# Low part of the A weights built by negated copy plus accumulating DMA, and new PSUM homes for the second tile's convolution and the third tile's turned operands

A Trainium2 kernel in raw Bass, reviewed for correctness before it was run.

## The reference

~~~python
import numpy as np
import jax
import jax.numpy as jnp
def _softmax(x, axis=-1):
    return jax.nn.softmax(x, axis=axis)
def _gelu(x):
    return jax.nn.gelu(x, approximate=True)
def _silu(x):
    return jax.nn.silu(x)
def _sigmoid(x):
    return jax.nn.sigmoid(x)
def _layernorm(x, axis=-1, eps=1e-05):
    m = jnp.mean(x, axis=axis, keepdims=True)
    v = jnp.var(x, axis=axis, keepdims=True)
    return (x - m) / jnp.sqrt(v + eps)
def _scatter_add(tgt, idx, src, axis=0):
    return tgt.at[idx].add(src)
def _segment_sum(src, seg, n):
    return jax.ops.segment_sum(src, seg, n)
kernel_name = 'mk_adaln_ffn_d1_seqx_r4_9f8172'
def setup_inputs(seed: int=0):
    np.random.seed(seed)
    _w = jnp.asarray
    def _rec_inputs():
        import jax
        import jax.numpy as jnp
        _rk = jax.random.key(seed)
        x = -0.0003929 + 0.9999 * jax.random.normal(jax.random.fold_in(_rk, 1), (64, 64, 1024), jnp.float32)
        _lenS = 64 - jax.random.randint(jax.random.fold_in(_rk, 7), (64,), 0, max(1, 64 // 4) + 1, jnp.int32)
        _lenS2 = 64 - jax.random.randint(jax.random.fold_in(_rk, 8), (64,), 0, max(1, 64 // 4) + 1, jnp.int32)
        itok_B_8_3872 = jax.random.randint(jax.random.fold_in(_rk, 11), (64,), 8, 3873, jnp.int32)
        return (x, itok_B_8_3872)
    x, itok_B_8_3872 = _rec_inputs()
    def _L0_cond_setup():
        import math
        import jax, jax.numpy as jnp
        import numpy as np
        H, N, B, L = (64, 64, 16, 1024)
        DT_MIN, DT_MAX = (0.001, 0.1)
        def _get_kernel(log_dt, C, log_A_real, A_imag, length):
            Cc = C[..., 0] + 1j * C[..., 1]
            dt = jnp.exp(log_dt)
            A = -jnp.exp(log_A_real) + 1j * A_imag
            dtA = A * dt[:, None]
            P = dtA[:, :, None] * jnp.arange(length, dtype=jnp.float32)
            Cs = Cc * (jnp.exp(dtA) - 1.0) / A
            K = 2.0 * jnp.einsum('hn,hnl->hl', Cs, jnp.exp(P)).real
            return K
        key = jax.random.key(seed)
        ks = jax.random.split(key, 6)
        u = jax.random.normal(ks[0], (B, H, L), dtype=jnp.float32)
        length = jax.random.randint(ks[1], (B,), 0, L)
        log_dt = jax.random.uniform(ks[2], (H,), dtype=jnp.float32) * (math.log(DT_MAX) - math.log(DT_MIN)) + math.log(DT_MIN)
        C = jax.random.normal(ks[3], (H, N, 2), dtype=jnp.float32)
        log_A_real = jnp.log(0.5 * jnp.ones((H, N), dtype=jnp.float32))
        A_imag = math.pi * jnp.broadcast_to(jnp.arange(N, dtype=jnp.float32), (H, N))
        D = jax.random.normal(ks[4], (H,), dtype=jnp.float32)
        return {'u': u, 'length': length, 'log_dt': log_dt, 'C': C, 'log_A_real': log_A_real, 'A_imag': A_imag, 'D': D}
    _L0_cond_all = _L0_cond_setup()
    _L0_cond_in = {k: v for k, v in _L0_cond_all.items() if k in ('log_dt', 'C', 'log_A_real', 'A_imag', 'D')}
    del _L0_cond_all
    def _L0_ffn_setup():
        import jax, jax.numpy as jnp
        import numpy as np
        BATCH, SEQ, D = (2, 512, 1024)
        K, TOPK, RANK = (64, 16, 16)
        ALPHA = 32.0
        SCALING = ALPHA / RANK
        key = jax.random.key(seed)
        k1, k2, k3, k4 = jax.random.split(key, 4)
        x = jax.random.normal(k1, (BATCH, SEQ, D), dtype=jnp.float32)
        A = jax.random.normal(k2, (K, RANK, D), dtype=jnp.float32) * 0.02
        B = jax.random.normal(k3, (K, D, RANK), dtype=jnp.float32) * 0.02
        Wr = jax.random.normal(k4, (K, D), dtype=jnp.float32) * 0.02
        return {'x': x, 'A': A, 'B': B, 'Wr': Wr}
    _L0_ffn_all = _L0_ffn_setup()
    _L0_ffn_in = {k: v for k, v in _L0_ffn_all.items() if k in ('A', 'B', 'Wr')}
    del _L0_ffn_all
    return {'x': x, 'itok_B_8_3872': itok_B_8_3872, 'L0_cond_log_dt': _L0_cond_in['log_dt'], 'L0_cond_C': _L0_cond_in['C'], 'L0_cond_log_A_real': _L0_cond_in['log_A_real'], 'L0_cond_A_imag': _L0_cond_in['A_imag'], 'L0_cond_D': _L0_cond_in['D'], 'L0_ffn_A': _L0_ffn_in['A'], 'L0_ffn_B': _L0_ffn_in['B'], 'L0_ffn_Wr': _L0_ffn_in['Wr']}
def reference(x, itok_B_8_3872, L0_cond_log_dt, L0_cond_C, L0_cond_log_A_real, L0_cond_A_imag, L0_cond_D, L0_ffn_A, L0_ffn_B, L0_ffn_Wr):
    import jax
    import jax.numpy as jnp
    def _L0_cond_ref(u, length, log_dt, C, log_A_real, A_imag, D):
        import math
        import jax, jax.numpy as jnp
        import numpy as np
        H, N, B, L = (64, 64, 16, 1024)
        DT_MIN, DT_MAX = (0.001, 0.1)
        def _get_kernel(log_dt, C, log_A_real, A_imag, length):
            Cc = C[..., 0] + 1j * C[..., 1]
            dt = jnp.exp(log_dt)
            A = -jnp.exp(log_A_real) + 1j * A_imag
            dtA = A * dt[:, None]
            P = dtA[:, :, None] * jnp.arange(length, dtype=jnp.float32)
            Cs = Cc * (jnp.exp(dtA) - 1.0) / A
            K = 2.0 * jnp.einsum('hn,hnl->hl', Cs, jnp.exp(P)).real
            return K
        Bq, Hq, Lq = u.shape
        mask = (jnp.arange(Lq) < length[:, None]).astype(u.dtype)
        u_m = u * mask[:, None, :]
        kernel = _get_kernel(log_dt, C, log_A_real, A_imag, Lq)
        n = 2 * Lq
        k_f = jnp.fft.rfft(kernel, n=n)
        u_f = jnp.fft.rfft(u_m, n=n)
        y = jnp.fft.irfft(u_f * k_f, n=n)[..., :Lq]
        y = y + u_m * D[:, None]
        return y * mask[:, None, :]
    def _L0_ffn_ref(x, A, B, Wr):
        import jax, jax.numpy as jnp
        import numpy as np
        BATCH, SEQ, D = (2, 512, 1024)
        K, TOPK, RANK = (64, 16, 16)
        ALPHA = 32.0
        SCALING = ALPHA / RANK
        prefix = x.shape[:-1]
        xf = x.reshape(-1, x.shape[-1])
        N = xf.shape[0]
        scores = xf @ Wr.T
        top_vals, top_idx = jax.lax.top_k(scores, TOPK)
        gates = jax.nn.softmax(top_vals, axis=-1)
        G = jnp.zeros((N, K), xf.dtype).at[jnp.arange(N)[:, None], top_idx].set(gates)
        h = jnp.einsum('nd,krd->nkr', xf, A)
        out = jnp.einsum('nkr,kdr->nd', h * G[:, :, None], B)
        return (out * SCALING).reshape(*prefix, -1)
    x = x + _L0_ffn_ref(_L0_cond_ref(x, itok_B_8_3872, L0_cond_log_dt, L0_cond_C, L0_cond_log_A_real, L0_cond_A_imag, L0_cond_D), L0_ffn_A, L0_ffn_B, L0_ffn_Wr)
    return x
_drawn_inputs = setup_inputs
def setup_inputs(seed=0):
    import zlib
    import numpy as np
    out = dict(_drawn_inputs(seed))
    spreads = {'L0_cond_log_A_real': (-0.6931471824645996, 0.2)}
    factors = {}
    for name, (base, spread) in spreads.items():
        noise = np.random.default_rng([zlib.crc32(name.encode()), seed]).standard_normal(out[name].shape)
        drawn = base * np.exp(spread * noise) if base else spread * noise
        out[name] = jnp.asarray(drawn.astype(out[name].dtype))
    for name, factor in factors.items():
        out[name] = (out[name] * factor).astype(out[name].dtype)
    return out
~~~

## The kernel before

This version passed the check below.

Parts that the change does not touch are left out, as marked.

~~~python
from contextlib import ExitStack
import concourse.bass as bass
from concourse import mybir
P = 128
B, H, L = 64, 64, 1024
N = 64
E, R = 64, 16
D = L
ER = E * R
HT = P // B
TILES = H // HT
NC = L // P
NE = ER // P
EW = ER + E
HALF = 512
TOPK = 16
SCALING = 32.0 / 16
W = P + 2
FED = NC - 1
MIDDLE = 4
NS = FED * B
QUAD, PAIR = 32, 16
SWAP = [(i + PAIR) % QUAD for i in range(QUAD)]
PAD = P - 1
EXACT = 2
KROW = 2 * P
NEG = -3.0e38
# ... lines 28 to 31 left out
ALU = mybir.AluOpType
ACT = mybir.ActivationFunctionType
ROUND = 12582912.0
# ... lines 35 to 38 left out
TWO_PI, PI = 6.2831850, 3.1415925
def build(nc, xt, x, length, parameters, a_t, b_t, wr_t, out):
# ... lines 41 to 49 left out
    moved = nc.dram_tensor("moved", (P, ER), F32, kind="Internal").ap()
    row_at = nc.dram_tensor("row_at", (HT, KROW), F32, kind="Internal").ap()
    weights_at = nc.dram_tensor("weights_at", (H, P), F32, kind="Internal").ap()
    moved_in = nc.dram_tensor("moved_in", (P, HT * P), F32, kind="Internal").ap()
    with ExitStack() as ctx:
        def sb(name, shape, dt=F32, where=ctx):
            return where.enter_context(nc.sbuf_tensor(name, shape, dt))
        def ps(name, shape):
            return ctx.enter_context(nc.psum_tensor(name, shape, F32))
        def sem(name):
            return ctx.enter_context(nc.semaphore(name))
# ... lines 61 to 130 left out
        H_PARTS = [(turn_ps[:, 0, 0:EW - 768], 768, EW - 768, ER - 768),
                   (h_ps[:, 1, 0:384], 384, 384, 384), (h_ps[:, 0, 0:384], 0, 384, 384)]
        scores = turn_ps[:, 0, ER - 768:EW - 768]
        in_ps = h_ps[:, 0, 0:HT * P].rearrange("p (h s) -> p h s", h=HT)
        k_ps = h_ps[:, 1, 0:HT * P].rearrange("p (h s) -> p h s", h=HT)
        in_ps_1 = out_ps[:, 0, 0:HT * P].rearrange("p (h s) -> p h s", h=HT)
        k_ps_1 = out_ps[:, 1, 0:HT * P].rearrange("p (h s) -> p h s", h=HT)
        conv_0 = [out_ps[:, n, :].rearrange("p (h c b) -> p h c b", h=HT, b=B) for n in range(2)]
        first_conv = turn_ps[:, 1, 0:HT * B].rearrange("p (h b) -> p h b", h=HT)
        x_last = xt_in[:, :, :].rearrange("p h n -> p (h n)")
        ENDS = [(out_ps[:, 0, :], slice(0, HALF)), (out_ps[:, 1, 0:HALF // 2], slice(HALF, HALF + HALF // 2)),
                (h_ps[:, 0, 0:HALF // 2], slice(HALF + HALF // 2, D))]
        HALVES = [(out_ps[:, half, :], slice(half * HALF, (half + 1) * HALF)) for half in range(2)]
        s_par, s_len, s_xt, s_x, s_out, s_t = (sem(n) for n in ("s_par", "s_len", "s_xt", "s_x", "s_out", "s_t"))
        s_w = [sem(f"s_w{i}") for i in range(1 + NC + NE)]
        s_iota, s_ident, s_calc, s_zeroed = sem("s_iota"), sem("s_ident"), sem("s_calc"), sem("s_zeroed")
        s_minus, s_rest_ps, s_blo, s_conv0, s_ym0 = (sem(n) for n in ("s_minus", "s_rest_ps", "s_blo", "s_conv0", "s_ym0"))
        s_mask, s_rates, s_tanh, s_turns, s_sins, s_far, s_farwave = (
            sem(n) for n in ("s_mask", "s_rates", "s_tanh", "s_turns", "s_sins", "s_far", "s_farwave"))
        s_whi, s_wlo = sem("s_whi"), sem("s_wlo")
        s_theta, s_whole, s_args, s_sine, s_decay, s_powers, s_other, s_raw = (
            sem(n) for n in ("s_theta", "s_whole", "s_args", "s_sine", "s_decay", "s_powers", "s_other", "s_raw"))
        s_ohi, s_olo, s_turned, s_inhi, s_inlo, s_kps, s_kcopy, s_kdone = (
            sem(n) for n in ("s_ohi", "s_olo", "s_turned", "s_inhi", "s_inlo", "s_kps", "s_kcopy", "s_kdone"))
        s_thi, s_tlo, s_xhi, s_xlo, s_near = (sem(n) for n in ("s_thi", "s_tlo", "s_xhi", "s_xlo", "s_near"))
        s_fed, s_first, s_swap, s_part, s_state, s_zhi, s_zlo = (
            sem(n) for n in ("s_fed", "s_first", "s_swap", "s_part", "s_state", "s_zhi", "s_zlo"))
# ... lines 158 to 170 left out
        FIRST_B = len(loads)
        loads += [(b_t[:, c, :], b_in[:, c, :], b_hi[:, c, :], b_lo[:, c, :]) for c in range(NE)]
        EARLY = [FIRST_B + c for c in (4, 5)]
        MIDST = [FIRST_B + c for c in (6, 7, 3, 2, 1, 0)]
        LATE = list(range(FIRST_B))
        REST_PS = [[turn_ps[:, 0, :], turn_ps[:, 1, :]], [out_ps[:, 0, :], h_ps[:, 0, :]]]
        HIGH = EARLY + MIDST + LATE
        LAGGED = EXACT + 1
        LOOP, END = LAGGED + 1, TILES - 3
        JM = P // QUAD
        TURNED = LAGGED + 3
        HELPED = LAGGED + 1
# ... lines 183 to 314 left out
        def _(pool):
            pool.iota(row_i[:, :], pattern=[[0, 1]], base=0, channel_multiplier=1).then_inc(s_iota, 1)
            pool.iota(grid_i[:, :], pattern=[[1, W]], base=0, channel_multiplier=0).then_inc(s_iota, 1)
            pool.iota(pos_i[:, :], pattern=[[P, NC]], base=0, channel_multiplier=1).then_inc(s_iota, 1)
            pool.memset(ident[:, :], 0.0).then_inc(s_ident, 1)
            pool.wait_ge(s_ident, 1)
            pool.affine_select(out=ident[:, :], in_=ident[:, :], compare_op=ALU.not_equal, fill=1.0,
                               base=0, pattern=[[-1, P]], channel_multiplier=1).then_inc(s_ident, 1)
            pool.memset(minus_f[:, :], 0.0).then_inc(s_minus, 1)
            pool.wait_ge(s_minus, 1)
            pool.affine_select(out=minus_f[:, :], in_=minus_f[:, :], compare_op=ALU.not_equal, fill=-1.0,
                               base=0, pattern=[[-1, P]], channel_multiplier=1).then_inc(s_minus, 1)
            pool.memset(k_sb[:, :, :], 0.0).then_inc(s_zeroed, 1)
            pool.memset(k_col[:, :], 0.0).then_inc(s_kclear, 1)
            pool.memset(first_skips, 0.0).then_inc(s_skips, 1)
            pool.dma_start(len_i[:, :], length.partition_broadcast(P)).then_inc(s_len, 16)
            pool.wait_ge(s_turns, 1)
            pool.wait_ge(s_powers, 1)
            pool.tensor_scalar(far_turn[:, 1, :], turns[:, :], float(P), None, ALU.mult).then_inc(s_away_turn, 1)
            pool.wait_ge(s_away_turn, 1)
            pool.tensor_scalar(far_turn[:, 0, :], far_turn[:, 1, :], 0.25, None, ALU.add).then_inc(s_away_turn, 1)
            pool.wait_ge(s_away_turn, 2)
            pool.tensor_scalar(far_sin[:, :, :], far_turn[:, :, :], ROUND, ROUND, ALU.add, ALU.subtract).then_inc(s_away_turn, 1)
            pool.wait_ge(s_kdone, 1)
            for i in range(HT):
                for block, source in first_rows(i, range(JM // 2, JM)):
                    pool.dma_start(block, source).then_inc(s_tpool[i], 16)
        @block.scalar
        def _(act):
            def split_weights(i):
                act.wait_ge(s_w[i], 16)
                _, arrived, hi, _ = loads[i]
                act.activation(hi, arrived, ACT.Copy).then_inc(s_whi, 1)
            def low_weights(n, half):
                act.wait_ge(s_rest_ps, 2 * n + half + 1)
                _, _, _, lo = loads[EARLY[n]]
                act.activation(lo[:, half * HALF:(half + 1) * HALF], REST_PS[n][half], ACT.Copy).then_inc(s_blo, 1)
            def theta(t):
                if not (isinstance(t, int) and t == 0):
                    act.wait_ge(s_sine, t)
                for i in range(HT):
                    turn = turns[:, bass.ds(HT * t + i, 1)]
                    act.activation(args[:, i, 0, :], grid[:, :], ACT.Identity, scale=turn, bias=phase_own[:, :]).then_inc(s_theta, 1)
                    act.activation(args[:, i, 1, :], grid[:, :], ACT.Identity, scale=turn, bias=phase_other[:, :]).then_inc(s_theta, 1)
            def sines(t):
                act.wait_ge(s_args, t + 1)
                act.activation(turned[:, :, :, :], args[:, :, :, :], ACT.Sin, scale=TWO_PI).then_inc(s_sine, 1)
            def decays(t):
                if not (isinstance(t, int) and t == 0):
                    act.wait_ge(s_powers, t)
                for i in range(HT):
                    act.activation(decay[:, i, :], grid[:, :], ACT.Exp, scale=rates[:, bass.ds(HT * t + i, 1)]).then_inc(s_decay, 1)
            def first_copies(t):
                if t <= EXACT:
                    act.wait_ge(s_conv, HT * t)
                else:
                    act.wait_ge(s_zlo, t - EXACT)
                for i in range(HT):
                    act.wait_ge(s_fed, HT * t + i + 1)
                    act.activation(z[:, 0, i, :], conv_ps[i][:, 0:B], ACT.Copy).then_inc(s_first, 1)
            def other_products(t):
                act.wait_ge(s_powers, t + 1)
                if t <= EXACT:
                    act.wait_ge(s_conv, HT * t)
                    act.wait_ge(s_kps, t)
                else:
                    act.wait_ge(s_olo, t - EXACT)
                for i in range(HT):
                    act.activation(out_raw[:, i, :], powers[:, i, 1, :], ACT.Copy, scale=beta[:, HT * t + i:HT * t + i + 1]).then_inc(s_other, 1)
            def high_out(t):
                act.wait_ge(s_raw, HT * t + HT)
                act.wait_ge(s_conv, HT * t)
                act.activation(o_hi[:, :, :], out_raw[:, :, :], ACT.Copy).then_inc(s_ohi, 1)
            def high_moved_in(t):
                act.wait_ge(s_inback, JM * 16 * (t + 1 - TURNED))
                act.wait_ge(s_fed, HT * t)
                act.activation(in_hi[:, :, :].rearrange("p h (q x) -> p h q x", q=JM),
                               square_in[:, :].rearrange("p (q h x) -> p h q x", q=JM, h=HT), ACT.Copy).then_inc(s_inhi, 1)
            def high_in(t):
                act.wait_ge(s_turned, t + 1)
                act.activation(in_hi[:, :, :], in_ps, ACT.Copy).then_inc(s_inhi, 1)
            def whole_in(t, source):
                act.wait_ge(s_turned, t + 1)
                act.activation(in_whole[:, :, :], source, ACT.Copy).then_inc(s_inhi, 1)
            def copy_k(t, source=k_ps):
                act.wait_ge(s_kps, t + 1)
                if isinstance(t, int) and t == 1:
                    for i in range(HT):
                        act.wait_ge(s_t0[i], JM // 2 * 16)
                        act.wait_ge(s_tpool[i], JM // 2 * 16)
                else:
                    act.wait_ge(s_t, HT * 16 * (t - 1))
                act.activation(k_sb[:, :, PAD:PAD + P], source, ACT.Copy).then_inc(s_kcopy, 1)
            def high_near(t):
                act.wait_ge(s_t, HT * 16 * t)
                act.activation(t_hi[:, :, :], t_lo[:, :, :].bitcast(F32), ACT.Copy).then_inc(s_thi, 1)
            def high_z(t):
                act.wait_ge(s_state, HT * (FED - 1) * (t + 1))
                act.activation(z_hi[:, :, :, :], z[:, :, :, :], ACT.Copy).then_inc(s_zhi, 1)
            def high_x(t):
                act.wait_ge(s_xt, 16 * t + 16)
                act.wait_ge(s_near, t)
                act.activation(xt_hi[:, :, :], xt_in[:, :, :], ACT.Copy).then_inc(s_xhi, 1)
            def high_y(t, i):
                act.wait_ge(s_ym, HT * t + i + 1)
                act.activation(y_hi[:, :, i * B:(i + 1) * B], y_m[:, :, i * B:(i + 1) * B], ACT.Copy).then_inc(s_yhi, 1)
# ... lines 421 to 458 left out
            def high_squares(t):
                act.wait_ge(s_back, JM * 16 * (t + 1 - LAGGED))
                act.wait_ge(s_down, 2 * t)
                act.activation(g_hi[:, :, :].rearrange("p c (q x) -> p c q x", q=JM),
                               square_sb[:, :].rearrange("p (q c x) -> p c q x", q=JM, c=NE), ACT.Copy).then_inc(s_ghi, 2)
            def tables(t):
                sines(t)
                decays(t)
                theta(t + 1)
            def first_step():
# ... lines 469 to 476 left out
                for n in range(2):
                    if n == 1:
                        for i in LATE[2:5]:
                            split_weights(i)
                    high_turned(0, n, 0, g_hi)
                decays(2)
                sines(2)
                other_products(2)
                high_out(2)
                high_in(2)
                high_x(2)
                theta(3)
                copy_k(2)
                first_copies(2)
                tables(3)
                for i in LATE[5:]:
                    split_weights(i)
            def second_step():
                exps(1)
                high_near(2)
                high_z(2)
                high_turned(1, 0, 2, g_hi)
                other_products(3)
                high_turned(1, 1, 2, g_hi)
                high_out(3)
                high_in(3)
                for i in range(HT):
                    high_y(2, i)
                high_x(3)
                copy_k(3)
                first_copies(3)
            def third_step():
                exps(2)
                high_near(3)
                sines(4)
                decays(4)
# ... lines 513 to 524 left out
                tables(5)
            def step(t, conv=True, prep=True, table=True, last_table=False):
                if not (isinstance(t, int) and t == LAGGED):
                    high_squares(t - 1)
# ... lines 529 to 568 left out
        def _(dve):
# ... lines 570 to 644 left out
            def turn_powers(t):
                dve.wait_ge(s_powers, t + 1)
                if not (isinstance(t, int) and t == TURNED):
                    dve.wait_ge(s_inlo, t - EXACT)
                dve.transpose(out=square_in[:, :].rearrange("p (m h x) -> p m h x", m=JM, h=HT),
                              in_=powers[:, :, 0, 0:P].rearrange("p h (m x) -> p m h x", m=JM)).then_inc(s_insquares, 1)
            def low_moved_in(t):
                dve.wait_ge(s_inhi, t + 1)
                dve.tensor_tensor(out=in_lo[:, :, :].rearrange("p h (q x) -> p h q x", q=JM),
                                  in0=square_in[:, :].rearrange("p (q h x) -> p h q x", q=JM, h=HT),
                                  in1=in_hi[:, :, :].rearrange("p h (q x) -> p h q x", q=JM).bitcast(F32),
                                  op=ALU.subtract).then_inc(s_inlo, 1)
            def low_in(t):
                dve.wait_ge(s_inhi, t + 1)
                dve.tensor_tensor(out=in_lo[:, :, :], in0=in_ps, in1=in_hi[:, :, :].bitcast(F32), op=ALU.subtract).then_inc(s_inlo, 1)
            def add_skip(t):
                dve.wait_ge(s_kcopy, t)
                at_zero = k_sb[:, :, PAD]
                dve.tensor_tensor(out=at_zero, in0=at_zero, in1=skip[:, bass.ds(HT * t, HT)], op=ALU.add).then_inc(s_kdone, 1)
            def low_near(t):
                dve.wait_ge(s_thi, t + 1 - EXACT)
                dve.tensor_tensor(out=t_lo[:, :, :], in0=t_lo[:, :, :].bitcast(F32), in1=t_hi[:, :, :].bitcast(F32),
                                  op=ALU.subtract).then_inc(s_tlo, 1)
            def low_x(t):
                dve.wait_ge(s_xhi, t + 1 - EXACT)
                dve.tensor_tensor(out=xt_lo[:, :, :], in0=xt_in[:, :, :], in1=xt_hi[:, :, :].bitcast(F32),
                                  op=ALU.subtract).then_inc(s_xlo, 1)
            def first_states(t):
                if not (isinstance(t, int) and 0 < t <= HELPED):
                    for i in range(HT):
                        dve.wait_ge(s_fed, HT * t + i + 1)
                        dve.tensor_copy(z[:, 0, i, :], conv_ps[i][:, 0:B]).then_inc(s_first, 1)
                dve.wait_ge(s_first, HT * t + HT)
            def states(t, chunks):
                n, moves = HT * t, FED - 1
                for c in chunks:
                    for i in range(HT):
                        if c > 1 and i == 0:
                            dve.wait_ge(s_state, moves * n + HT * (c - 1))
                        dve.scalar_tensor_tensor(out=part[:, i, :], in0=z[:, c - 1, i, :], scalar=step_own[:, bass.ds(n + i, 1)],
                                                 in1=conv_ps[i][:, c * B:(c + 1) * B], op0=ALU.mult, op1=ALU.add).then_inc(s_part, 1)
                    dve.stream_shuffle(swapped[:, :, :], z[:, c - 1, :, :], SWAP).then_inc(s_swap, 1)
                    dve.wait_ge(s_part, moves * n + HT * c)
                    for i in range(HT):
                        if i == 0:
                            dve.wait_ge(s_swap, moves * t + c)
                        dve.scalar_tensor_tensor(out=z[:, c, i, :], in0=swapped[:, i, :], scalar=step_other[:, bass.ds(n + i, 1)],
                                                 in1=part[:, i, :], op0=ALU.mult, op1=ALU.add).then_inc(s_state, 1)
            def low_z(t):
                dve.wait_ge(s_zhi, t + 1 - EXACT)
                dve.tensor_tensor(out=z_lo[:, :, :, :], in0=z[:, :, :, :], in1=z_hi[:, :, :, :].bitcast(F32), op=ALU.subtract).then_inc(s_zlo, 1)
            def mask_y(t, i):
                dve.wait_ge(s_conv, HT * t + i + 1)
                dve.tensor_tensor(out=y_m[:, :, i * B:(i + 1) * B], in0=conv_ps[i][:, :].rearrange("p (c b) -> p c b", b=B),
                                  in1=mask[:, :, :], op=ALU.mult).then_inc(s_ym, 1)
            def mask_chunks(first, end, done):
                n = first // (NC // 2)
                for i in range(HT):
                    held = first_conv[:, i:i + 1, :] if end == 1 else conv_0[n][:, i, first - n * (NC // 2):end - n * (NC // 2), :]
                    dve.tensor_tensor(out=y_m[:, first:end, i * B:(i + 1) * B], in0=held,
                                      in1=mask[:, first:end, :], op=ALU.mult).then_inc(done, 1)
            def low_y(t, i):
                head = slice(i * B, (i + 1) * B)
                dve.wait_ge(s_yhi, HT * (t - EXACT) + i + 1)
                dve.tensor_tensor(out=y_lo[:, :, head], in0=y_m[:, :, head], in1=y_hi[:, :, head].bitcast(F32),
                                  op=ALU.subtract).then_inc(s_ylo, 1)
            def low_up(n):
                _, c0, width, _ = H_PARTS[n]
                columns = slice(c0, c0 + width)
                dve.wait_ge(s_whi, len(HIGH))
                dve.wait_ge(s_up, 3 + n + 1)
                dve.tensor_tensor(out=a_lo[:, :, columns], in0=a_in[:, :, columns], in1=a_hi[:, :, columns].bitcast(F32),
                                  op=ALU.subtract).then_inc(s_wlo, 1)
            def low_weights(i):
                dve.wait_ge(s_whi, HIGH.index(i) + 1)
                _, arrived, hi, lo = loads[i]
                dve.tensor_tensor(out=lo, in0=arrived, in1=hi.bitcast(F32), op=ALU.subtract).then_inc(s_wlo, 1)
            def first_kernel():
                dve.wait_ge(s_kps, 1)
                dve.wait_ge(s_zeroed, 1)
                dve.wait_ge(s_skips, 2)
                dve.tensor_tensor(out=k_sb[:, :, PAD:PAD + P], in0=k_ps, in1=first_skips, op=ALU.add).then_inc(s_kdone, 1)
            def turn_far():
                dve.wait_ge(s_away_turn, 3)
                dve.tensor_tensor(out=far_turn[:, :, :], in0=far_turn[:, :, :], in1=far_sin[:, :, :], op=ALU.subtract).then_inc(s_far, 1)
            def make_steps():
                dve.wait_ge(s_farwave, 2)
# ... lines 732 to 928 left out
            def add_last(t, n):
# ... lines 930 to 933 left out
                dve.scalar_tensor_tensor(out=x_last[:, columns], in0=psum, scalar=gate_scale[:, :],
                                         in1=x_last[:, columns], op0=ALU.mult, op1=ALU.add).then_inc(s_o, 1)
            def first_step():
                gate(0)
# ... lines 938 to 948 left out
                low_gated(0, 0)
                low_weights(MIDST[5])
                states(1, range(2, 4))
                low_gated(0, 1)
                states(1, range(4, FED))
                arguments(2)
                scale_of(0)
                add_rows(0, 0)
                make_powers(2)
                out_factors(2)
                for i in range(HT):
                    mask_y(1, i)
                low_out(2)
                low_in(2)
                low_x(2)
                arguments(3)
                add_skip(2)
                add_rows(0, 1)
            def second_step():
                first_states(2)
                states(2, range(1, MIDDLE))
                gate(1)
                states(2, range(MIDDLE, FED))
                gates_of(1)
                gate_part(1, 0)
                low_up(0)
                low_near(2)
                gate_part(1, 1)
                low_z(2)
                sum_gates()
                gate_part(1, 2)
                make_powers(3)
                out_factors(3)
                low_gated(1, 0)
                low_gated(1, 1)
                for i in range(HT):
                    mask_y(2, i)
                low_out(3)
                low_in(3)
                low_up(1)
                for i in range(HT):
                    low_y(2, i)
                low_x(3)
                low_up(2)
                scale_of(1)
                add_rows(1, 0)
                add_skip(3)
                add_rows(1, 1)
            def third_step():
                first_states(3)
# ... lines 999 to 1108 left out
        def _(pe):
            def whole_b(n, half):
                _, arrived, hi, _ = loads[EARLY[n]]
                pe.wait_ge(s_whi, n + 1)
                columns = slice(half * HALF, (half + 1) * HALF)
                pe.matmul(REST_PS[n][half], ident[:, :], arrived[:, columns], start=True, stop=False)
                pe.matmul(REST_PS[n][half], minus[:, :], hi[:, columns], start=False, stop=True).then_inc(s_rest_ps, 1)
            def keep_on(count):
                for n in range(count):
                    pe.matmul(h_ps[:, 0, 0:P], ident[:, :], ident[:, :], start=True, stop=True)
            def turn_in(t, target=in_ps):
                pe.wait_ge(s_powers, t + 1)
                for i in range(HT):
                    last = pe.transpose(target[:, i, :], powers[:, i, 0, 0:P], ident[:, :])
                last.then_inc(s_turned, 1)
            def kernel_row(t):
                pe.wait_ge(s_olo, t + 1 - EXACT)
                pe.matmul(k_ps, real[:, :], o_hi[:, :, 0:P], start=True, stop=False)
                pe.matmul(k_ps, real[:, :], o_lo[:, :, 0:P], start=False, stop=True).then_inc(s_kps, 1)
            def whole_row(t, target):
                pe.wait_ge(s_raw, HT * t + HT)
                pe.matmul(target, real[:, :].bitcast(F32), out_raw[:, :, 0:P], start=True, stop=True).then_inc(s_kps, 1)
            def feed(t):
                pe.wait_ge(s_inlo, t + 1 - EXACT)
                pe.wait_ge(s_xlo, t + 1 - EXACT)
                pe.wait_ge(s_ym, HT * t)
                for i in range(HT):
                    fed = conv_ps[i][:, 0:NS]
                    pe.matmul(fed, in_hi[:, i, :], xt_hi[:, i, 0:NS], start=True, stop=False)
                    pe.matmul(fed, in_hi[:, i, :], xt_lo[:, i, 0:NS], start=False, stop=False)
                    pe.matmul(fed, in_lo[:, i, :], xt_hi[:, i, 0:NS], start=False, stop=True).then_inc(s_fed, 1)
            def weighed_row():
                pe.wait_ge(s_weigh, 2)
                pe.wait_ge(s_powers, 1)
                for i in range(HT):
                    for part in range(2):
                        last = pe.matmul(k_ps[:, i, :], weigh[:, part, i:i + 1].to_broadcast([P, P]), powers[:, i, part, 0:P],
                                         start=part == 0, stop=part == 1)
                last.then_inc(s_kps, 1)
            def whole_feed(t, heads=range(HT)):
                pe.wait_ge(s_inhi, t + 1)
                pe.wait_ge(s_xt, 16 * t + 16)
                if t:
                    pe.wait_ge(s_part, HT * (FED - 1) * t)
                for i in heads:
                    pe.matmul(conv_ps[i][:, 0:NS], in_whole[:, i, :], xt_in[:, i, 0:NS], start=True, stop=True).then_inc(s_fed, 1)
            def near(t):
                pe.wait_ge(s_tlo, t + 1 - EXACT)
                pe.wait_ge(s_part, HT * (FED - 1) * (t + 1))
                for i in range(HT):
                    pe.matmul(conv_ps[i][:, :], t_hi[:, i, :], xt_hi[:, i, :], start=True, stop=False)
                    pe.matmul(conv_ps[i][:, :], t_hi[:, i, :], xt_lo[:, i, :], start=False, stop=False)
                    last = pe.matmul(conv_ps[i][:, :], t_lo[:, i, :], xt_hi[:, i, :], start=False, stop=False)
                last.then_inc(s_near, 1)
            def from_states(t):
                pe.wait_ge(s_zlo, t + 1 - EXACT)
                for i in range(HT):
                    later = conv_ps[i][:, B:NC * B].rearrange("p (c b) -> p c b", b=B)
                    pe.matmul(later, o_hi[:, i, 1:P + 1], z_hi[:, :, i, :], start=False, stop=False)
                    pe.matmul(later, o_hi[:, i, 1:P + 1], z_lo[:, :, i, :], start=False, stop=False)
                    pe.matmul(later, o_lo[:, i, 1:P + 1], z_hi[:, :, i, :], start=False, stop=True).then_inc(s_conv, 1)
            def whole_near_0(i, first, end):
                n = first // (NC // 2)
# ... lines 1172 to 1174 left out
            def whole_from_states_0(n):
                first, end = (1, NC // 2) if n == 0 else (NC // 2, NC)
                pe.wait_ge(s_state, HT * (end - 2))
                for i in range(HT):
                    later = conv_0[n][:, i, first - n * (NC // 2):, :]
                    pe.matmul(later, out_raw[:, i, 1:P + 1], z[:, first - 1:end - 1, i, :], start=False, stop=i == HT - 1,
                              skip_group_check=True).then_inc(s_conv0 if n == 0 else s_conv, 1)
            def whole_conv(t):
                pe.wait_ge(s_t, HT * 16 * t)
                pe.wait_ge(s_part, HT * (FED - 1) * (t + 1))
                for i in range(HT):
                    last = pe.matmul(conv_ps[i][:, :], t_lo[:, i, :].bitcast(F32), xt_in[:, i, :], start=True, stop=False)
                last.then_inc(s_near, 1)
                pe.wait_ge(s_state, HT * (FED - 1) * (t + 1))
                for i in range(HT):
                    later = conv_ps[i][:, B:NC * B].rearrange("p (c b) -> p c b", b=B)
                    pe.matmul(later, out_raw[:, i, 1:P + 1], z[:, :, i, :], start=False, stop=True).then_inc(s_conv, 1)
            def product_high(o, hi, w_hi, w_lo, columns, order, first=False):
                for c in order:
                    for moving in (w_hi, w_lo):
                        pe.matmul(o, hi[:, c, :], moving[:, c, columns], start=first and c == order[0] and moving is w_hi, stop=False)
            def product_low(o, lo, w_hi, columns, order):
                for c in order:
                    last = pe.matmul(o, lo[:, c, :], w_hi[:, c, columns], start=False, stop=c == order[-1])
                return last
            def whole_product(n, c):
                o, c0, width, _ = H_PARTS[n]
                return pe.matmul(o, y_m[:, c, :], a_in[:, c, c0:c0 + width], start=c == 0, stop=c == NC - 1)
            def up(t, conv, first=False):
                for n, (o, c0, width, _) in enumerate(H_PARTS):
                    if first:
                        pe.wait_ge(s_wlo, len(MIDST) + n + 1)
                    if n == 1 and conv:
                        pe.wait_ge(s_kcopy, TURNED - 1 if summed(t + 1) else t + 1)
                    product_high(o, y_hi, a_hi, a_lo, slice(c0, c0 + width), range(NC), first=True)
                    if n == 0:
                        pe.wait_ge(s_ylo, HT * (t - EXACT) + HT)
                    product_low(o, y_lo, a_hi, slice(c0, c0 + width), range(NC)).then_inc(s_up, 1)
            def turn_hg(blocks):
                for c in blocks:
                    last = pe.transpose(turn_ps[:, c // 4, (c % 4) * P:(c % 4 + 1) * P], hg[:, c * P:(c + 1) * P], ident[:, :])
                return last
            def down_high(half, order, first=False):
                product_high(out_ps[:, half, :], g_hi, b_hi, b_lo, slice(half * HALF, (half + 1) * HALF), order, first)
            def down_low(half):
                product_low(out_ps[:, half, :], g_lo, b_hi, slice(half * HALF, (half + 1) * HALF), (4, 5, 6, 7, 0, 1, 2, 3)).then_inc(s_down, 1)
            def first_step():
                pe.wait_ge(s_w[0], 16)
                pe.wait_ge(s_blo, 2 * len(EARLY))
                for c in range(NC // 2):
                    if c < 2:
                        pe.wait_ge(s_ym0, HT * c + HT)
                    if c == NC // 2 - 1:
                        whole_from_states_0(1)
                    pe.wait_ge(s_w[1 + c], 16)
                    for n in range(len(H_PARTS)):
                        whole_product(n, c)
                pe.wait_ge(s_ym, HT)
                for n in range(len(H_PARTS)):
                    for c in range(NC // 2, NC):
                        if n == 2 and c == NC - 2:
                            pe.wait_ge(s_hg, 2)
                            turn_hg((7, 6, 5, 4)).then_inc(s_turn, 1)
                        pe.wait_ge(s_w[1 + c], 16)
                        last = whole_product(n, c)
                    last.then_inc(s_up, 1)
                    if n == 0:
                        turn_in(1, in_ps_1)
# ... lines 1243 to 1246 left out
                pe.wait_ge(s_kcopy, 1)
                pe.wait_ge(s_wlo, 2)
                down_high(0, (4, 5, 6, 7), first=True)
                pe.wait_ge(s_hg, 3)
                turn_hg((3, 2, 1, 0)).then_inc(s_turn, 1)
                down_high(1, (4, 5, 6, 7), first=True)
                pe.wait_ge(s_ghi, 2)
                pe.wait_ge(s_wlo, len(MIDST))
                down_high(0, (0, 1, 2, 3))
                pe.wait_ge(s_glo, 2)
                down_low(0)
                whole_conv(1)
                turn_in(2)
                down_high(1, (0, 1, 2, 3))
                down_low(1)
                kernel_row(2)
                feed(2)
            def second_step():
                pe.wait_ge(s_glo, 2)
                pe.wait_ge(s_ym, 2 * HT)
                pe.wait_ge(s_kcopy, 2)
                for n in range(len(H_PARTS)):
                    for c in range(NC):
                        last = whole_product(n, c)
                    last.then_inc(s_up, 1)
                pe.wait_ge(s_hg, 5)
                turn_hg((7, 6, 5, 4)).then_inc(s_turn, 1)
                near(2)
                pe.wait_ge(s_hg, 6)
                turn_hg((3, 2, 1, 0)).then_inc(s_turn, 1)
                from_states(2)
                turn_in(3)
# ... lines 1279 to 1294 left out
                down_high(half, range(NE), first=True)
                if half == 0:
                    pe.wait_ge(s_glo, 2 * t + 2)
                down_low(half)
            def third_step():
                pe.wait_ge(s_glo, 4)
                pe.wait_ge(s_yhi, HT)
                up(2, True, first=True)
                pe.wait_ge(s_hg, 8)
                turn_hg((7, 6, 5, 4)).then_inc(s_turn, 1)
                near(3)
                pe.wait_ge(s_hg, 9)
                turn_hg((3, 2, 1, 0)).then_inc(s_turn, 1)
# ... lines 1308 to 1311 left out
                feed(4)
            def step(t, conv=True, prep=True):
                second = isinstance(t, int) and t == LAGGED
                if second:
                    pe.wait_ge(s_glo, 2 * t)
                pe.wait_ge(s_hg, 3 * t)
                pe.wait_ge(s_yhi, HT * (t - EXACT) + HT)
                up(t, conv)
                if conv:
                    near(t + 1)
                    from_states(t + 1)
                if not second:
                    down(t - 1, 0)
# ... lines 1325 to 1379 left out
def kernel(x, itok_B_8_3872, L0_cond_log_dt, L0_cond_C, L0_cond_log_A_real, L0_cond_A_imag, L0_cond_D,
# ... lines 1381 to 1406 left out
    args = {name: nc.dram_tensor(f"in_{name}", a.shape, mybir.dt.from_np(a.dtype), kind="ExternalInput").ap()
            for name, a in arrays.items()}
    out = nc.dram_tensor("out", (B, H, L), F32, kind="ExternalOutput").ap()
# ... lines 1410 to 1413 left out
~~~

## The change

The change takes the three VectorE subtractions that formed `a_lo` out of the early steps. ScalarE instead writes the negated rounded weights into `a_lo`, and a GpSimd DMA with `accum_op=ALU.add` adds the original weights from DRAM. The first column group is ready early enough that tile 1's last H part can already use the split product. Tile 1's convolution moves to `h_ps`, and tile 2's turned input and kernel row move to `turn_ps`. `feed(2)` then no longer waits for tile 1's masking, and the VectorE and ScalarE queues are reordered to match.

~~~diff
--- before.py
+++ after.py
@@ -135,8 +135,11 @@
         k_ps = h_ps[:, 1, 0:HT * P].rearrange("p (h s) -> p h s", h=HT)
         in_ps_1 = out_ps[:, 0, 0:HT * P].rearrange("p (h s) -> p h s", h=HT)
         k_ps_1 = out_ps[:, 1, 0:HT * P].rearrange("p (h s) -> p h s", h=HT)
         conv_0 = [out_ps[:, n, :].rearrange("p (h c b) -> p h c b", h=HT, b=B) for n in range(2)]
+        conv_1 = [h_ps[:, i, :] for i in range(HT)]
+        in_ps_2 = turn_ps[:, 0, 0:HT * P].rearrange("p (h s) -> p h s", h=HT)
+        k_ps_2 = turn_ps[:, 1, 0:HT * P].rearrange("p (h s) -> p h s", h=HT)
         first_conv = turn_ps[:, 1, 0:HT * B].rearrange("p (h b) -> p h b", h=HT)
         x_last = xt_in[:, :, :].rearrange("p h n -> p (h n)")
         ENDS = [(out_ps[:, 0, :], slice(0, HALF)), (out_ps[:, 1, 0:HALF // 2], slice(HALF, HALF + HALF // 2)),
                 (h_ps[:, 0, 0:HALF // 2], slice(HALF + HALF // 2, D))]
@@ -147,8 +150,9 @@
         s_minus, s_rest_ps, s_blo, s_conv0, s_ym0 = (sem(n) for n in ("s_minus", "s_rest_ps", "s_blo", "s_conv0", "s_ym0"))
         s_mask, s_rates, s_tanh, s_turns, s_sins, s_far, s_farwave = (
             sem(n) for n in ("s_mask", "s_rates", "s_tanh", "s_turns", "s_sins", "s_far", "s_farwave"))
         s_whi, s_wlo = sem("s_whi"), sem("s_wlo")
+        s_hilast, s_minus_hi, s_alo = sem("s_hilast"), sem("s_minus_hi"), [sem(f"s_alo_{n}") for n in range(3)]
         s_theta, s_whole, s_args, s_sine, s_decay, s_powers, s_other, s_raw = (
             sem(n) for n in ("s_theta", "s_whole", "s_args", "s_sine", "s_decay", "s_powers", "s_other", "s_raw"))
         s_ohi, s_olo, s_turned, s_inhi, s_inlo, s_kps, s_kcopy, s_kdone = (
             sem(n) for n in ("s_ohi", "s_olo", "s_turned", "s_inhi", "s_inlo", "s_kps", "s_kcopy", "s_kdone"))
@@ -338,14 +342,34 @@
             pool.wait_ge(s_kdone, 1)
             for i in range(HT):
                 for block, source in first_rows(i, range(JM // 2, JM)):
                     pool.dma_start(block, source).then_inc(s_tpool[i], 16)
+            pool.wait_ge(s_minus_hi, 1)
+            pool.dma_start(a_lo[:, :, 0:384], a_t[:, :, 0:384], accum_op=ALU.add).then_inc(s_alo[2], 16)
+            pool.wait_ge(s_minus_hi, 2)
+            pool.dma_start(a_lo[:, :, 768:ER], a_t[:, :, 768:ER], accum_op=ALU.add).then_inc(s_alo[0], 16)
+            pool.dma_start(a_lo[:, :, ER:EW], wr_t, accum_op=ALU.add).then_inc(s_alo[0], 16)
+            pool.wait_ge(s_minus_hi, 3)
+            pool.dma_start(a_lo[:, :, 384:768], a_t[:, :, 384:768], accum_op=ALU.add).then_inc(s_alo[1], 16)
         @block.scalar
         def _(act):
             def split_weights(i):
                 act.wait_ge(s_w[i], 16)
                 _, arrived, hi, _ = loads[i]
                 act.activation(hi, arrived, ACT.Copy).then_inc(s_whi, 1)
+            def high_last():
+                for i in LATE[5:]:
+                    act.wait_ge(s_w[i], 16)
+                act.activation(a_hi[:, NC // 2:NC, 0:384], a_in[:, NC // 2:NC, 0:384], ACT.Copy).then_inc(s_hilast, 1)
+            def split_rest(i):
+                _, arrived, hi, _ = loads[i]
+                act.activation(hi[:, 384:ER], arrived[:, 384:ER], ACT.Copy).then_inc(s_whi, 1)
+            def minus_high(n, up_before, highs):
+                _, c0, width, _ = H_PARTS[n]
+                act.wait_ge(s_up, up_before)
+                act.wait_ge(s_hilast, 1)
+                act.wait_ge(s_whi, highs)
+                act.activation(a_lo[:, :, c0:c0 + width], a_in[:, :, c0:c0 + width], ACT.Copy, scale=-1.0).then_inc(s_minus_hi, 1)
             def low_weights(n, half):
                 act.wait_ge(s_rest_ps, 2 * n + half + 1)
                 _, _, _, lo = loads[EARLY[n]]
                 act.activation(lo[:, half * HALF:(half + 1) * HALF], REST_PS[n][half], ACT.Copy).then_inc(s_blo, 1)
@@ -389,11 +413,11 @@
                 act.wait_ge(s_inback, JM * 16 * (t + 1 - TURNED))
                 act.wait_ge(s_fed, HT * t)
                 act.activation(in_hi[:, :, :].rearrange("p h (q x) -> p h q x", q=JM),
                                square_in[:, :].rearrange("p (q h x) -> p h q x", q=JM, h=HT), ACT.Copy).then_inc(s_inhi, 1)
-            def high_in(t):
+            def high_in(t, source=in_ps):
                 act.wait_ge(s_turned, t + 1)
-                act.activation(in_hi[:, :, :], in_ps, ACT.Copy).then_inc(s_inhi, 1)
+                act.activation(in_hi[:, :, :], source, ACT.Copy).then_inc(s_inhi, 1)
             def whole_in(t, source):
                 act.wait_ge(s_turned, t + 1)
                 act.activation(in_whole[:, :, :], source, ACT.Copy).then_inc(s_inhi, 1)
             def copy_k(t, source=k_ps):
@@ -479,31 +503,37 @@
                         for i in LATE[2:5]:
                             split_weights(i)
                     high_turned(0, n, 0, g_hi)
                 decays(2)
+                high_last()
+                minus_high(2, 3, len(HIGH) - 4)
                 sines(2)
+                high_x(2)
                 other_products(2)
                 high_out(2)
-                high_in(2)
-                high_x(2)
+                high_in(2, in_ps_2)
                 theta(3)
-                copy_k(2)
+                copy_k(2, k_ps_2)
                 first_copies(2)
+                for i in range(HT):
+                    high_y(1, i)
                 tables(3)
                 for i in LATE[5:]:
-                    split_weights(i)
+                    split_rest(i)
             def second_step():
                 exps(1)
                 high_near(2)
                 high_z(2)
+                minus_high(0, 4, len(HIGH))
                 high_turned(1, 0, 2, g_hi)
                 other_products(3)
                 high_turned(1, 1, 2, g_hi)
                 high_out(3)
                 high_in(3)
                 for i in range(HT):
                     high_y(2, i)
                 high_x(3)
+                minus_high(1, 5, len(HIGH))
                 copy_k(3)
                 first_copies(3)
             def third_step():
                 exps(2)
@@ -653,11 +683,11 @@
                 dve.tensor_tensor(out=in_lo[:, :, :].rearrange("p h (q x) -> p h q x", q=JM),
                                   in0=square_in[:, :].rearrange("p (q h x) -> p h q x", q=JM, h=HT),
                                   in1=in_hi[:, :, :].rearrange("p h (q x) -> p h q x", q=JM).bitcast(F32),
                                   op=ALU.subtract).then_inc(s_inlo, 1)
-            def low_in(t):
+            def low_in(t, source=in_ps):
                 dve.wait_ge(s_inhi, t + 1)
-                dve.tensor_tensor(out=in_lo[:, :, :], in0=in_ps, in1=in_hi[:, :, :].bitcast(F32), op=ALU.subtract).then_inc(s_inlo, 1)
+                dve.tensor_tensor(out=in_lo[:, :, :], in0=source, in1=in_hi[:, :, :].bitcast(F32), op=ALU.subtract).then_inc(s_inlo, 1)
             def add_skip(t):
                 dve.wait_ge(s_kcopy, t)
                 at_zero = k_sb[:, :, PAD]
                 dve.tensor_tensor(out=at_zero, in0=at_zero, in1=skip[:, bass.ds(HT * t, HT)], op=ALU.add).then_inc(s_kdone, 1)
@@ -692,11 +722,11 @@
                                                  in1=part[:, i, :], op0=ALU.mult, op1=ALU.add).then_inc(s_state, 1)
             def low_z(t):
                 dve.wait_ge(s_zhi, t + 1 - EXACT)
                 dve.tensor_tensor(out=z_lo[:, :, :, :], in0=z[:, :, :, :], in1=z_hi[:, :, :, :].bitcast(F32), op=ALU.subtract).then_inc(s_zlo, 1)
-            def mask_y(t, i):
+            def mask_y(t, i, conv=conv_ps):
                 dve.wait_ge(s_conv, HT * t + i + 1)
-                dve.tensor_tensor(out=y_m[:, :, i * B:(i + 1) * B], in0=conv_ps[i][:, :].rearrange("p (c b) -> p c b", b=B),
+                dve.tensor_tensor(out=y_m[:, :, i * B:(i + 1) * B], in0=conv[i][:, :].rearrange("p (c b) -> p c b", b=B),
                                   in1=mask[:, :, :], op=ALU.mult).then_inc(s_ym, 1)
             def mask_chunks(first, end, done):
                 n = first // (NC // 2)
                 for i in range(HT):
@@ -704,18 +734,11 @@
                     dve.tensor_tensor(out=y_m[:, first:end, i * B:(i + 1) * B], in0=held,
                                       in1=mask[:, first:end, :], op=ALU.mult).then_inc(done, 1)
             def low_y(t, i):
                 head = slice(i * B, (i + 1) * B)
-                dve.wait_ge(s_yhi, HT * (t - EXACT) + i + 1)
+                dve.wait_ge(s_yhi, HT * (t + 1 - EXACT) + i + 1)
                 dve.tensor_tensor(out=y_lo[:, :, head], in0=y_m[:, :, head], in1=y_hi[:, :, head].bitcast(F32),
                                   op=ALU.subtract).then_inc(s_ylo, 1)
-            def low_up(n):
-                _, c0, width, _ = H_PARTS[n]
-                columns = slice(c0, c0 + width)
-                dve.wait_ge(s_whi, len(HIGH))
-                dve.wait_ge(s_up, 3 + n + 1)
-                dve.tensor_tensor(out=a_lo[:, :, columns], in0=a_in[:, :, columns], in1=a_hi[:, :, columns].bitcast(F32),
-                                  op=ALU.subtract).then_inc(s_wlo, 1)
             def low_weights(i):
                 dve.wait_ge(s_whi, HIGH.index(i) + 1)
                 _, arrived, hi, lo = loads[i]
                 dve.tensor_tensor(out=lo, in0=arrived, in1=hi.bitcast(F32), op=ALU.subtract).then_inc(s_wlo, 1)
@@ -951,30 +974,31 @@
                 states(1, range(2, 4))
                 low_gated(0, 1)
                 states(1, range(4, FED))
                 arguments(2)
+                mask_y(1, 0, conv_1)
+                make_powers(2)
+                low_x(2)
+                out_factors(2)
+                low_out(2)
+                low_in(2, in_ps_2)
+                mask_y(1, 1, conv_1)
+                arguments(3)
+                add_skip(2)
                 scale_of(0)
                 add_rows(0, 0)
-                make_powers(2)
-                out_factors(2)
-                for i in range(HT):
-                    mask_y(1, i)
-                low_out(2)
-                low_in(2)
-                low_x(2)
-                arguments(3)
-                add_skip(2)
                 add_rows(0, 1)
             def second_step():
                 first_states(2)
                 states(2, range(1, MIDDLE))
                 gate(1)
+                for i in range(HT):
+                    low_y(1, i)
                 states(2, range(MIDDLE, FED))
                 gates_of(1)
                 gate_part(1, 0)
-                low_up(0)
+                gate_part(1, 1)
                 low_near(2)
-                gate_part(1, 1)
                 low_z(2)
                 sum_gates()
                 gate_part(1, 2)
                 make_powers(3)
@@ -984,13 +1008,11 @@
                 for i in range(HT):
                     mask_y(2, i)
                 low_out(3)
                 low_in(3)
-                low_up(1)
                 for i in range(HT):
                     low_y(2, i)
                 low_x(3)
-                low_up(2)
                 scale_of(1)
                 add_rows(1, 0)
                 add_skip(3)
                 add_rows(1, 1)
@@ -1120,19 +1142,20 @@
                 pe.wait_ge(s_powers, t + 1)
                 for i in range(HT):
                     last = pe.transpose(target[:, i, :], powers[:, i, 0, 0:P], ident[:, :])
                 last.then_inc(s_turned, 1)
-            def kernel_row(t):
+            def kernel_row(t, target=k_ps):
                 pe.wait_ge(s_olo, t + 1 - EXACT)
-                pe.matmul(k_ps, real[:, :], o_hi[:, :, 0:P], start=True, stop=False)
-                pe.matmul(k_ps, real[:, :], o_lo[:, :, 0:P], start=False, stop=True).then_inc(s_kps, 1)
+                pe.matmul(target, real[:, :], o_hi[:, :, 0:P], start=True, stop=False)
+                pe.matmul(target, real[:, :], o_lo[:, :, 0:P], start=False, stop=True).then_inc(s_kps, 1)
             def whole_row(t, target):
                 pe.wait_ge(s_raw, HT * t + HT)
                 pe.matmul(target, real[:, :].bitcast(F32), out_raw[:, :, 0:P], start=True, stop=True).then_inc(s_kps, 1)
             def feed(t):
                 pe.wait_ge(s_inlo, t + 1 - EXACT)
                 pe.wait_ge(s_xlo, t + 1 - EXACT)
-                pe.wait_ge(s_ym, HT * t)
+                if not (isinstance(t, int) and t == EXACT):
+                    pe.wait_ge(s_ym, HT * t)
                 for i in range(HT):
                     fed = conv_ps[i][:, 0:NS]
                     pe.matmul(fed, in_hi[:, i, :], xt_hi[:, i, 0:NS], start=True, stop=False)
                     pe.matmul(fed, in_hi[:, i, :], xt_lo[:, i, 0:NS], start=False, stop=False)
@@ -1178,17 +1201,17 @@
                 for i in range(HT):
                     later = conv_0[n][:, i, first - n * (NC // 2):, :]
                     pe.matmul(later, out_raw[:, i, 1:P + 1], z[:, first - 1:end - 1, i, :], start=False, stop=i == HT - 1,
                               skip_group_check=True).then_inc(s_conv0 if n == 0 else s_conv, 1)
-            def whole_conv(t):
-                pe.wait_ge(s_t, HT * 16 * t)
-                pe.wait_ge(s_part, HT * (FED - 1) * (t + 1))
-                for i in range(HT):
-                    last = pe.matmul(conv_ps[i][:, :], t_lo[:, i, :].bitcast(F32), xt_in[:, i, :], start=True, stop=False)
+            def whole_near_1():
+                pe.wait_ge(s_t, HT * 16)
+                for i in range(HT):
+                    last = pe.matmul(conv_1[i], t_lo[:, i, :].bitcast(F32), xt_in[:, i, :], start=True, stop=False)
                 last.then_inc(s_near, 1)
-                pe.wait_ge(s_state, HT * (FED - 1) * (t + 1))
-                for i in range(HT):
-                    later = conv_ps[i][:, B:NC * B].rearrange("p (c b) -> p c b", b=B)
+            def whole_from_states_1():
+                pe.wait_ge(s_state, 2 * HT * (FED - 1))
+                for i in range(HT):
+                    later = conv_1[i][:, B:NC * B].rearrange("p (c b) -> p c b", b=B)
                     pe.matmul(later, out_raw[:, i, 1:P + 1], z[:, :, i, :], start=False, stop=True).then_inc(s_conv, 1)
             def product_high(o, hi, w_hi, w_lo, columns, order, first=False):
                 for c in order:
                     for moving in (w_hi, w_lo):
@@ -1201,15 +1224,16 @@
                 o, c0, width, _ = H_PARTS[n]
                 return pe.matmul(o, y_m[:, c, :], a_in[:, c, c0:c0 + width], start=c == 0, stop=c == NC - 1)
             def up(t, conv, first=False):
                 for n, (o, c0, width, _) in enumerate(H_PARTS):
-                    if first:
-                        pe.wait_ge(s_wlo, len(MIDST) + n + 1)
+                    if first and n < 2:
+                        pe.wait_ge(s_whi, len(HIGH))
+                        pe.wait_ge(s_alo[n], 16 * (2 - n))
                     if n == 1 and conv:
                         pe.wait_ge(s_kcopy, TURNED - 1 if summed(t + 1) else t + 1)
                     product_high(o, y_hi, a_hi, a_lo, slice(c0, c0 + width), range(NC), first=True)
                     if n == 0:
-                        pe.wait_ge(s_ylo, HT * (t - EXACT) + HT)
+                        pe.wait_ge(s_ylo, HT * (t + 1 - EXACT) + HT)
                     product_low(o, y_lo, a_hi, slice(c0, c0 + width), range(NC)).then_inc(s_up, 1)
             def turn_hg(blocks):
                 for c in blocks:
                     last = pe.transpose(turn_ps[:, c // 4, (c % 4) * P:(c % 4 + 1) * P], hg[:, c * P:(c + 1) * P], ident[:, :])
@@ -1252,24 +1276,31 @@
                 down_high(1, (4, 5, 6, 7), first=True)
                 pe.wait_ge(s_ghi, 2)
                 pe.wait_ge(s_wlo, len(MIDST))
                 down_high(0, (0, 1, 2, 3))
+                whole_near_1()
                 pe.wait_ge(s_glo, 2)
                 down_low(0)
-                whole_conv(1)
-                turn_in(2)
+                whole_from_states_1()
                 down_high(1, (0, 1, 2, 3))
+                turn_in(2, in_ps_2)
                 down_low(1)
-                kernel_row(2)
+                kernel_row(2, k_ps_2)
                 feed(2)
             def second_step():
                 pe.wait_ge(s_glo, 2)
                 pe.wait_ge(s_ym, 2 * HT)
                 pe.wait_ge(s_kcopy, 2)
-                for n in range(len(H_PARTS)):
+                for n in range(2):
                     for c in range(NC):
                         last = whole_product(n, c)
                     last.then_inc(s_up, 1)
+                o, c0, width, _ = H_PARTS[2]
+                pe.wait_ge(s_yhi, HT)
+                pe.wait_ge(s_alo[2], 16)
+                product_high(o, y_hi, a_hi, a_lo, slice(c0, c0 + width), range(NC), first=True)
+                pe.wait_ge(s_ylo, HT)
+                product_low(o, y_lo, a_hi, slice(c0, c0 + width), range(NC)).then_inc(s_up, 1)
                 pe.wait_ge(s_hg, 5)
                 turn_hg((7, 6, 5, 4)).then_inc(s_turn, 1)
                 near(2)
                 pe.wait_ge(s_hg, 6)
@@ -1297,9 +1328,9 @@
                     pe.wait_ge(s_glo, 2 * t + 2)
                 down_low(half)
             def third_step():
                 pe.wait_ge(s_glo, 4)
-                pe.wait_ge(s_yhi, HT)
+                pe.wait_ge(s_yhi, 2 * HT)
                 up(2, True, first=True)
                 pe.wait_ge(s_hg, 8)
                 turn_hg((7, 6, 5, 4)).then_inc(s_turn, 1)
                 near(3)
@@ -1314,9 +1345,9 @@
                 second = isinstance(t, int) and t == LAGGED
                 if second:
                     pe.wait_ge(s_glo, 2 * t)
                 pe.wait_ge(s_hg, 3 * t)
-                pe.wait_ge(s_yhi, HT * (t - EXACT) + HT)
+                pe.wait_ge(s_yhi, HT * (t + 1 - EXACT) + HT)
                 up(t, conv)
                 if conv:
                     near(t + 1)
                     from_states(t + 1)
~~~

## The check

The check is the build for the chip, then a run in the instruction-level simulator with its race detector on. The run must end, and the outputs must be finite and agree with the reference within bounds. The ways it can end:

A. it passes
B. a data race: two accesses to the same memory (SBUF, PSUM or DRAM) that nothing orders, a PSUM bank conflict among them
C. a semaphore race: a wait that different increments can meet, or an increment or clear that is not ordered with a wait and can change what the wait sees
D. deadlock or hang: instructions wait on each other for ever, whether the build finds the cycle, the simulator stops, or the run times out
E. NaN or inf turns up in an output or on the way
F. wrong values: finite, but they differ from the reference by more than the check allows
G. a read of memory that was never written or still holds another tile's data, or an access out of bounds
H. the build refuses the kernel: no space, an operand or instruction that the hardware rules do not allow, or a check of the builder such as low-precision accumulation
I. the chip stops the program with an error

## The review, before the run

**Negated copy and accumulate (`a_in`, `a_hi`, `a_lo`).** The removed `low_up` waited on `s_up`, so `a_lo` probably shares bytes with `a_in`. The new code must be safe in that case.
- `minus_high(2, 3, len(HIGH) - 4)` overwrites columns 0:384. By `s_up` 3, the first step has finished reading them.
- The second step now runs `whole_product` only for `range(2)`, so nothing reads those columns as `a_in` again.
- High parts are taken first. `s_whi` 13 is 2 + 6 + 5, covering A chunks 0–3. `s_hilast` covers chunks 4–7 of columns 0:384.
- `minus_high(0, 4, 17)` and `minus_high(1, 5, 17)` follow second-step parts 0 and 1. `split_rest` brings `s_whi` to 17.
- `s_minus_hi` rises in the order n = 2, 0, 1. Pool issues 0:384, then 768:ER and ER:EW, then 384:768, which agrees.
- `s_alo[0]` takes two DMAs, and PE waits for 16·(2−0) = 32, their sum. `s_alo[1]` and `s_alo[2]` take one DMA each and are awaited at 16.

Rounding is symmetric, so −round(a) + a gives the same low part as before. The DMA skill page allows both accumulate and a cast to float32r from GpSimd.

**`h_ps` as `conv_1`.** The earlier H parts there were consumed by `s_hg` 3, which PE awaits before `whole_near_1`. `mask_y(1, 0, conv_1)` reads bank 0 after `s_conv` 3, while PE may write bank 1. The next PE writer of `h_ps` follows `pe.wait_ge(s_ym, 2 * HT)`. The start/stop pattern is that of the old `whole_conv`.

**`turn_ps` as `in_ps_2` and `k_ps_2`.** Both banks held the turned hg. PE's wait on `s_glo` 2 precedes `turn_in(2, in_ps_2)` and `kernel_row(2, k_ps_2)`. Part 0 of the second step rewrites bank 0 after `feed(2)` has awaited `s_inlo` 1. Bank 1 is rewritten after `s_kcopy` 2.

**`feed(2)` without `s_ym`.** It overwrites `conv_ps`, whose readers were the first copies and `states(1)`. PE has already awaited `s_state` 2·2·6 = 24. Each state write follows its `s_part` wait, so all those reads are ordered.

**`y_m`, `y_hi`, `y_lo`.** `high_y(1, i)` awaits `s_ym` 3 and 4, and `low_y(1, i)` awaits `s_yhi` 1 and 2. Second-step part 2 awaits 2 and 2. Tile 2 uses 3 and 4, then 4 in `third_step` and `s_ylo` 4 in `up`. `step(3)` awaits `s_yhi` 6, so the shift is consistent. Overwriting `y_hi`, `y_lo` and `y_m` for tile 2 follows `s_conv` 5, behind PE's part 2. DVE has by then passed `low_y(1, i)`, so ScalarE's read of `y_m` is done too.

**Deadlock.**
- First step: `mask_y(1, 0, conv_1)` needs PE through `whole_from_states_1`. That needs `gate_part`, `low_gated`, `low_weights`, `add_skip(1)` and `states(1)`, all earlier on DVE.
- `low_x(2)` needs `high_x(2)`, which comes after `sines(2)` and needs `s_near` 2 and the tile-2 load.
- Second step: part 2 needs `low_y(1, i)`, behind `gate(1)`. The scores come from part 0. The first step's PE wait on `s_hg` 2 before part 2 finishes shows that `gate` does not wait for all three parts.

**Semaphore races.** Each changed compute counter is raised by one engine only.

**Numerics.** Tile 1's scores still use the whole fp32 product. Only part 2 moves to hi/lo products, as later tiles already do.

**Least trusted.** The accumulating DMA from F32 into float32r `a_lo` is the least certain: a builder rule against that pairing cannot be excluded from the text shown. Next are the unseen sync queue, now that `add_rows(0, 0)` follows `low_x(2)`, and any unseen aliasing of `y_hi`/`y_lo`. Neither shows a concrete fault.

Chances: A 0.68, B 0.08, C 0.02, D 0.06, E 0.01, F 0.03, G 0.02, H 0.09, I 0.01.

Forecast: A

## The result

The version passed the check. It also gave the right result on a Trainium2 chip.

## Why

The run decides the outcome: the build accepted the kernel, the simulator with its race detector found nothing, and the outputs agreed. What follows is the ordering that can be read in the code. None of the slips named was run.

**`a_lo` and `a_in`.**
- The new copy reads `a_in` and writes `a_lo`, and the DMA fetches the originals again from `a_t` and `wr_t`. That fits two names for the same bytes, though their declarations are left out. The safety argument takes this harder case.
- Columns 0:384 are overwritten after `act.wait_ge(s_up, up_before)` with 3, so the first step's three parts are done.
- By then `s_whi` 13 is 2 + 6 + 5: EARLY, MIDST, `loads[0]` and A chunks 0–3. `high_last()` has taken chunks 4–7 of those columns.
- The late chunks then go through `split_rest(i)`, which reads only `arrived[:, 384:ER]`. Keeping `split_weights(i)` there would round columns already overwritten by `minus_high(2, …)`, if the bytes are shared.
- `minus_high(0, 4, len(HIGH))` and `minus_high(1, 5, len(HIGH))` follow `s_up` 4 and 5, which the second step's two whole products raise.

**The accumulating DMAs.**
- ScalarE raises `s_minus_hi` for parts 2, 0 and 1 in that order. Pool issues 0:384, then 768:EW as two DMAs, then 384:768, so each DMA starts after its own seed is written.
- The two DMAs on `s_alo[0]` bring 32, and PE waits for `16 * (2 - n)` = 32 at n = 0. A wait for 16 could be met by a mixture of both.

**`h_ps` as `conv_1`.**
- `whole_near_1()` stands after PE's wait for `s_hg` 3, where the old H parts have been consumed.
- `mask_y(1, 0, conv_1)` waits for `s_conv` 3 and reads bank 0. PE may then be writing head 1, which lies in bank 1.
- PE writes `h_ps` again only behind `pe.wait_ge(s_ym, 2 * HT)`.

**`conv_ps` and `feed(2)`.**
- The dropped `s_ym` wait protected masks that used to read `conv_ps`. Tile 1's masks now read `conv_1`.
- The remaining readers are the first copies and the `states(1, …)` steps. PE has passed `pe.wait_ge(s_state, 2 * HT * (FED - 1))`, which is 24, both tiles' full count.
- In the new VectorE order `mask_y(1, 1, …)` comes after `low_in(2, …)`, so `s_inlo` 1 does not cover it. With that order, dropping the wait without moving the convolution would let `feed(2)` overwrite head 1 before it is masked.

**`turn_ps` as `in_ps_2` and `k_ps_2`.**
- `turn_in(2, in_ps_2)` follows PE's wait for `s_glo` 2.
- Part 0 of the second step rewrites bank 0 after `feed(2)` has waited for `s_inlo` 1, hence after both readers.
- Bank 1 is rewritten only after `s_kcopy` 2.

**Counts of `s_yhi` and `s_ylo`.** Tile 1 now adds two to each. The waits moved with them: 2 in the second step, 4 in the third, and 6 for `s_yhi` in `step(3)`.

**Numbers.** Negation does not change a symmetric rounding, so the seed is minus the high part and the DMA's sum is the low part. Tile 1's scores lie in part 0, which is still a whole product.

The evidence does not settle whether `a_lo` really shares `a_in`'s bytes, nor how DMA accumulation rounds into `a_lo`. The bodies of `gate` and `low_gated` and the sync queue are left out, so the waits taken from them are inferred.

## On a chip

A simulator pass leaves open the chip's own timing and how its DMA accumulation behaves: the Trainium skill's page "DMA: Bandwidth & Descriptors" says an accumulate reads its destination and writes later with nothing holding the bytes, so only semaphore waits protect `a_lo`. Here the chip's result was also right, which settles the values for what was run and not every possible timing.

## The review in hindsight

The forecast was right. The deciding steps were treating `a_lo` as an overlay of `a_in` and counting `s_whi` to 13 and 17, pairing `s_minus_hi` with Pool's order, and finding a substitute for the dropped `s_ym` wait: "PE has already awaited `s_state` 2·2·6 = 24."

There is one real gap. The deadlock paragraph never follows the new chain from ScalarE through Pool to PE.
- PE's wait on `s_alo[2]` needs Pool's first accumulate, which needs `minus_high(2, 3, …)`. That stands in ScalarE's `first_step`, and its own waits and those of `high_last()` are for `s_up` 3, the arrived loads and earlier high parts.
- In the second step `minus_high(0, 4, …)` and `minus_high(1, 5, …)` wait for PE's parts 0 and 1, which stand before the wait on `s_alo[2]` in PE order.

PE's waits on `s_alo[0]` and `s_alo[1]` come later still, in `up(2, True, first=True)` of the third step. So these waits close no cycle among themselves, and the run ended. The chance given to a builder rule against the float32r accumulate was reasonable caution, and the build closed it.

## What to carry to other kernels

When a subtraction is replaced by a negated copy plus an accumulating DMA, list every reader of the overwritten bytes and check that each wait covers the last one, rounding passes that run late included. When two DMAs in flight together raise one semaphore, wait for the full sum. When a wait is dropped because a buffer moved, find which wait now orders the old buffer's remaining readers, and recount every wait on a counter that gained increments.
